# A change to a kernel

A Trainium2 kernel in raw Bass. Each change is traced through the code before it is run; then its result is given, and at the end why.

## The inputs

From the reference program:

~~~python
kernel_name = 'mk_conv_preact_d1_conv_nchw128_79d41f'
_drawn_inputs = setup_inputs
def setup_inputs(seed: int = 0):
    np.random.seed(seed)
    _w = jnp.asarray
    def _rec_inputs():
        import jax
        import jax.numpy as jnp
        _gk = jax.random.key(seed)
        x = -8.268e-05 + 0.9999 * jax.random.normal(jax.random.fold_in(_gk, 1), (8, 128, 224, 224), jnp.float32)
        return x
    x = _rec_inputs()
    def _L0_conv_setup():
        import jax, jax.numpy as jnp
        import numpy as np
        WS = 7
        NUM_HEADS = 4
        key = jax.random.key(seed)
        k1, k2, k3 = jax.random.split(key, 3)
        B, C, H, W = (8, 128, 224, 224)
        x = jax.random.normal(k1, (B, C, H, W), dtype=jnp.float32)
        w_qkv = jax.random.normal(k2, (3 * C, C), dtype=jnp.float32) * C ** (-0.5)
        w_proj = jax.random.normal(k3, (C, C), dtype=jnp.float32) * C ** (-0.5)
        return {'x': x, 'w_qkv': w_qkv, 'w_proj': w_proj}
    _L0_conv_all = _L0_conv_setup()
    _L0_conv_in = {k: v for k, v in _L0_conv_all.items() if k in ('w_qkv', 'w_proj', )}
    del _L0_conv_all
    return {
        "x": x,
        "L0_conv_w_qkv": _L0_conv_in["w_qkv"],
        "L0_conv_w_proj": _L0_conv_in["w_proj"],
    }
def setup_inputs(seed=0):
    import zlib
    import numpy as np
    out = dict(_drawn_inputs(seed))
    spreads = {}
    factors = {}
    for name, (base, spread) in spreads.items():
        noise = np.random.default_rng([zlib.crc32(name.encode()), seed]).standard_normal(out[name].shape)
        drawn = base * np.exp(spread * noise) if base else spread * noise
        out[name] = jnp.asarray(drawn.astype(out[name].dtype))
    for name, factor in factors.items():
        out[name] = (out[name] * factor).astype(out[name].dtype)
    return out
~~~

## The kernel

This version passes the check below. Lines that stand in the diff are not repeated here, as marked.

~~~python
import concourse.bass as bass
from concourse import mybir
from contextlib import ExitStack
def window_attention_groupnorm_kernel(nc, x, w_qkv_t, w_proj_t, group_mean, out):
    FP32 = mybir.dt.float32
    ALU = mybir.AluOpType
    ACT = mybir.ActivationFunctionType
    AX = mybir.AxisListType
    B, C, H, W = x.shape
    WS = 7
    N = WS * WS
    NH = 4
    HD = C // NH
    SCALE = HD ** -0.5
    EPS = 1e-5
    GP = 64
    P = 128
    assert C == P and H % WS == 0 and W % WS == 0
    STRIPS = H // WS
    STRIP = WS * W
# ... lines 21 to 44 stand in the diff
            return ctx.enter_context(nc.sbuf_tensor(name, shape, FP32))
        def pb(name, shape):
            return ctx.enter_context(nc.psum_tensor(name, shape, FP32))
        def sem(name):
# ... lines 49 to 100 stand in the diff
        s_s = sem("scores_ready")
        s_max = sem("max_ready")
        s_sub = sem("max_subtracted")
# ... lines 104 to 116 stand in the diff
        def wait_alone(eng, *waits):
# ... lines 118 to 412 stand in the diff
    from concourse.bass_utils import run_bass_kernel_spmd
    nc = bacc.Bacc("TRN2", target_bir_lowering=False, num_devices=1)
    arrays = {
        "x": np.ascontiguousarray(x),
        "w_qkv_t": np.ascontiguousarray(np.asarray(L0_conv_w_qkv).T),
        "w_proj_t": np.ascontiguousarray(np.asarray(L0_conv_w_proj).T),
        "group_mean": np.kron(np.eye(32, dtype=np.float32), np.full((4, 4), 0.25, np.float32)),
    }
    dt = mybir.dt.float32
    args = [nc.dram_tensor(n, a.shape, dt, kind="ExternalInput").ap() for n, a in arrays.items()]
    out = nc.dram_tensor("out", arrays["x"].shape, dt, kind="ExternalOutput").ap()
    window_attention_groupnorm_kernel(nc, *args, out)
    r = run_bass_kernel_spmd(nc, [arrays], core_ids=[0])
    return r.results[0]["out"]
~~~

## The check

Each version is built for the chip and then run in the instruction-level simulator with its race detector on. The run must end, and the outputs must be finite and agree with the reference within bounds. A version can fail by a data race, a semaphore race, a deadlock, NaN or inf, wrong values, a read of memory that it has not written, or a refusal by the build. The simulator fills memory that was never written with NaN and refuses most reads of bytes that still belong to an earlier tile. The race detector takes semaphore waits and drains, with what follows from them, as order. Queue order serves between TensorE's matmuls and transposes, except in the row-tile case below; on another engine it does not order a compute instruction's write after an earlier compute instruction's read, whatever the distance. It also counts as data races, when nothing orders them, two engines on one PSUM bank and 32-partition quadrant, reads included; two matmuls from different row tiles of one tiling mode into one bank and quadrant; and two Pool instructions in which different Q7 cores both read or both write the same 16 partitions, the cores being counted from each operand's start partition. A wait on an engine's compute instruction covers its earlier compute instructions. Most reads of SBUF or PSUM bytes last written under another tensor's name are refused, padding included.

## Change 1, to the kernel above

~~~diff
--- before.py
+++ after.py
@@ -21,24 +21,23 @@
     OCT = 8
     PAIRS = OCT // 2
     OPS = W // WS // OCT
-    OW = OCT * WS
     TOK = OCT * N
-    COLS = PAIRS * N
-    NSTRIP = B * STRIPS
-    NOCT = NSTRIP * OPS
     SLOTS = 2
     BODY = SLOTS * OPS
-    ITERS = NSTRIP // SLOTS
+    IPI = STRIPS // SLOTS
+    NOCT = B * STRIPS * OPS
     BANK = 512
-    RING = 4
-    SCH = 2 * STRIP
+    PAIR_COLS = BANK // 2
+    VRING = 4
+    SBUFS = 2
+    BN = 448
+    SCH = BODY * BN
     SN = H * W // SCH
-    SBUFS = 4
-    BN = 448
-    BNS = SCH // BN
+    LAST_STATS = IPI - 1
+    assert SN * SCH == H * W and SN < LAST_STATS + 1 and SN % SBUFS == 0
     x_strip = x.rearrange("b c (s r) w -> b c s (r w)", r=WS)
     out_strip = out.rearrange("b c (s r) w -> b c s (r w)", r=WS)
-    x_chunk = x.rearrange("b c (s r) w -> b c s (r w)", r=2 * WS)
+    x_chunk = x.rearrange("b c h w -> b c (h w)").rearrange("b c (n k) -> b c n k", k=SCH)
     ctx = ExitStack()
     with ctx:
         def sb(name, shape):
@@ -49,52 +48,54 @@
             return ctx.enter_context(nc.semaphore(name))
         w_qkv = sb("w_qkv", [P, 3 * C])
         w_proj = sb("w_proj", [P, C])
-        gmat = sb("gmat", [P, P])
+        group = sb("group", [P, P])
         x_stat = sb("x_stat", [P, SBUFS, SCH])
-        bn = sb("bn", [P, SN * BNS, 6])
+        bn = sb("bn", [P, SN * BODY, 6])
         mv = sb("mv", [P, 2])
-        mv_all = sb("mv_all", [P, 2, B])
-        gmean = sb("gmean", [P, B])
-        dev = sb("dev", [P, B])
-        dev2 = sb("dev2", [P, B])
-        spread = sb("spread", [P, B])
-        gvar = sb("gvar", [P, B])
-        minus_half = sb("minus_half", [P, B])
-        rstd = sb("rstd", [P, B])
-        gm_rstd = sb("gm_rstd", [P, B])
-        coef_all = sb("coef_all", [P, B, 2])
-        coef = sb("coef", [P, SLOTS, 2])
+        gmean = sb("gmean", [P, 1])
+        dev = sb("dev", [P, 1])
+        dev2 = sb("dev2", [P, 1])
+        spread = sb("spread", [P, 1])
+        gvar = sb("gvar", [P, 1])
+        minus_half = sb("minus_half", [P, 1])
+        gm_rstd = sb("gm_rstd", [P, 1])
+        coef_next = sb("coef_next", [P, 2])
+        coef = sb("coef", [P, 2])
         x_in = sb("x_in", [P, SLOTS, STRIP])
         x_out = sb("x_out", [P, SLOTS, STRIP])
         xn = sb("xn", [P, 2, OCT, GP])
-        qk = sb("qk", [P, 2, 2, OCT, GP])
-        v_sb = sb("v_sb", [P, RING, PAIRS, C])
-        att = sb("att", [P, RING, NH, COLS])
-        smax = sb("smax", [P, COLS])
-        half = sb("half", [P, 2, COLS])
-        den = sb("den", [P, 2, COLS])
-        lden = sb("lden", [P, COLS])
-        rden = sb("rden", [P, 2, COLS])
-        ao = sb("ao", [P, 2, OCT, N])
-        ps_all = pb("ps_all", [P, 8, BANK])
-        ps_s = ps_all[:, 0:4, 0:COLS]
-        VB, KB, QB, OB = 4, 5, 6, 7
+        keys = sb("keys", [P, 2, OCT, GP])
+        queries = sb("queries", [P, 2, OCT, NH, N])
+        values = sb("values", [P, VRING, PAIRS, C])
+        att = sb("att", [P, 2, PAIRS, NH, N])
+        smax = sb("smax", [P, PAIRS, N])
+        half = sb("half", [P, PAIRS, 2, N])
+        den = sb("den", [P, 2, PAIRS, N])
+        rden = sb("rden", [P, PAIRS, N])
+        attended = sb("attended", [P, 2, OCT, N])
+        ps_s = pb("ps_scores", [P, PAIRS, PAIR_COLS])
+        ps_v = pb("ps_v", [P, PAIRS, C])
+        ps_k = pb("ps_k", [P, BANK])
+        ps_q = pb("ps_q", [P, BANK])
+        ps_o = pb("ps_attended", [P, 2, BANK])
+        ps_p = pb("ps_projected", [P, BANK])
+        GCOL = BANK - 1
+        scores_ps = ps_s[:, :, 0:NH * N].rearrange("p a (h n) -> p a h n", h=NH)
         s_w = sem("weights_loaded")
         s_passed = sem("waits_passed")
-        s_xs = [sem(f"stat_loaded{i}") for i in range(SBUFS)]
+        s_pad = sem("pads_zeroed")
+        s_xs = [sem(f"stat_chunk_loaded{i}") for i in range(SBUFS)]
         s_bn = sem("bn_done")
-        s_agg = sem("bn_aggregated")
-        s_mv = sem("mean_var_kept")
-        s_gm = sem("group_mean_ready")
-        s_c = sem("coef_steps_dve")
-        s_gv = sem("group_var_ready")
-        s_cp = sem("coef_steps_pool")
-        s_pad = sem("pads_zeroed")
+        s_mv = sem("channel_stats_ready")
+        s_gm = sem("group_mean_in_psum")
+        s_c = sem("group_steps_done")
+        s_gv = sem("group_var_in_psum")
+        s_cp = sem("coef_steps_done")
         s_x = [sem(f"strip_loaded{i}") for i in range(SLOTS)]
         s_st = [sem(f"strip_stored{i}") for i in range(SLOTS)]
-        s_cc = sem("coef_chosen")
         s_xn = sem("normalised")
-        s_qk_ps = sem("qk_in_psum")
+        s_q_ps = sem("q_in_psum")
+        s_k_ps = sem("k_in_psum")
         s_v_ps = sem("v_in_psum")
         s_qk = sem("qk_copied")
         s_v = sem("v_copied")
@@ -104,13 +105,14 @@
         s_e = sem("exp_ready")
         s_half = sem("half_sums_ready")
         s_den = sem("denominator_ready")
-        s_ln = sem("log_ready")
         s_r = sem("reciprocal_ready")
         s_a = sem("weights_normalised")
         s_o_ps = sem("attended_in_psum")
         s_o = sem("attended_copied")
         s_p = sem("projected")
         s_res = sem("residual_added")
+        GROUP_STEPS = 5
+        COEF_STEPS = 4
         def need(eng, semaphore, value):
             if not isinstance(value, int) or value > 0:
                 eng.wait_ge(semaphore, value)
@@ -118,295 +120,340 @@
             for semaphore, value in waits:
                 need(eng, semaphore, value)
             eng.sem_inc(s_passed, 1)
-        def iterations(eng, body):
-            body(0)
-            with eng.Fori(1, ITERS - 1) as i:
-                body(i)
-            body(ITERS - 1)
         def octet_pixels(buffer, slot, o):
             part = buffer[:, slot, :].rearrange("p (r w c) -> p w r c", r=WS, c=WS)
             return part[:, o * OCT:(o + 1) * OCT, :, :]
+        def ahead(i, o, by):
+            return i + (o + by) // BODY, (o + by) % BODY
+        def number(i, o):
+            return i * BODY + o
         block = ctx.enter_context(nc.Block())
         @block.sync
         def _(sp):
+            def one(view, b, s):
+                if isinstance(b, int) and isinstance(s, int):
+                    return view[b, :, s, :]
+                pick = lambda v: slice(v, v + 1) if isinstance(v, int) else bass.ds(v, 1)
+                return view[pick(b), :, pick(s), :].rearrange("a c s w -> (a c s) w")
+            def load(b, s, slot):
+                sp.dma_start(x_in[:, slot, :], one(x_strip, b, s)).then_inc(s_x[slot], 16)
+            def stat_load(b, n, buf):
+                need(sp, s_bn, (b * SN + n - SBUFS + 1))
+                sp.dma_start(x_stat[:, buf, :], one(x_chunk, b, n)).then_inc(s_xs[buf], 16)
+            def iteration(b, j, next_strips):
+                for slot in range(SLOTS):
+                    sp.wait_ge(s_res, number(b * IPI + j, (slot + 1) * OPS))
+                    sp.dma_start(one(out_strip, b, j * SLOTS + slot),
+                                 x_out[:, slot, :]).then_inc(s_st[slot], 16)
+                    if next_strips:
+                        load(next_strips[0], next_strips[1] + slot, slot)
+            def image(b, last=False):
+                with sp.Fori(0, SN // SBUFS - 1) as turn:
+                    for k in range(SBUFS):
+                        j = turn * SBUFS + k
+                        iteration(b, j, (b, j * SLOTS + SLOTS))
+                        if not last:
+                            stat_load(b + 1, j + SBUFS, k)
+                for j in range(SN - SBUFS, IPI - 1):
+                    iteration(b, j, (b, j * SLOTS + SLOTS))
+                if not last:
+                    iteration(b, IPI - 1, (b + 1, 0))
+                else:
+                    iteration(b, IPI - 1, None)
             sp.dma_start(w_qkv[:, :], w_qkv_t).then_inc(s_w, 16)
             sp.dma_start(w_proj[:, :], w_proj_t).then_inc(s_w, 16)
-            sp.dma_start(gmat[:, :], group_mean).then_inc(s_w, 16)
-            def stat_load(b, n):
-                sp.dma_start(x_stat[:, n % SBUFS, :], x_chunk[b, :, n, :]
-                             if isinstance(b, int) else
-                             x_chunk[bass.ds(b, 1), :, n, :].rearrange("a c w -> (a c) w")
-                             ).then_inc(s_xs[n % SBUFS], 16)
+            sp.dma_start(group[:, :], group_mean).then_inc(s_w, 16)
             for n in range(SN):
-                if n >= SBUFS:
-                    sp.wait_ge(s_bn, n - SBUFS + 1)
-                stat_load(0, n)
-            with sp.Fori(1, B) as b:
-                for n in range(SN):
-                    sp.wait_ge(s_bn, b * SN + (n - SBUFS + 1))
-                    stat_load(b, n)
-            def at(view, s):
-                if isinstance(s, int):
-                    return view[s // STRIPS, :, s % STRIPS, :]
-                return view[bass.ds(s // STRIPS, 1), :, bass.ds(s % STRIPS, 1), :].rearrange(
-                    "a c s w -> (a c s) w")
-            def load(s, slot):
-                sp.dma_start(x_in[:, slot, :], at(x_strip, s)).then_inc(s_x[slot], 16)
-            def body(i):
-                for slot in range(SLOTS):
-                    s = i * SLOTS + slot
-                    sp.wait_ge(s_res, s * OPS + OPS)
-                    sp.dma_start(at(out_strip, s), x_out[:, slot, :]).then_inc(s_st[slot], 16)
-                    if not (isinstance(i, int) and i == ITERS - 1):
-                        load(s + SLOTS, slot)
+                stat_load(0, n, n % SBUFS)
             for slot in range(SLOTS):
-                load(slot, slot)
-            iterations(sp, body)
+                load(0, slot, slot)
+            for n in range(SBUFS):
+                stat_load(1, n, n)
+            image(0)
+            with sp.Fori(1, B - 1) as b:
+                for n in range(SBUFS):
+                    stat_load(b + 1, n, n)
+                image(b)
+            image(B - 1, last=True)
             for slot in range(SLOTS):
-                sp.wait_ge(s_st[slot], 16 * ITERS)
+                sp.wait_ge(s_st[slot], 16 * B * IPI)
         @block.gpsimd
         def _(pool):
             pool.memset(xn[:, :, :, :], 0.0).then_inc(s_pad, 1)
-            pool.memset(qk[:, :, :, :, :], 0.0).then_inc(s_pad, 1)
+            pool.memset(keys[:, :, :, :], 0.0).then_inc(s_pad, 1)
+            pool.memset(queries[:, :, :, :, :], 0.0).then_inc(s_pad, 1)
             pool.memset(minus_half[:, :], -0.5).then_inc(s_pad, 1)
-            pool.wait_ge(s_pad, 3)
-            pool.wait_ge(s_c, 5)
-            pool.tensor_tensor(rstd[:, :], gvar[:, :], minus_half[:, :], ALU.pow).then_inc(s_cp, 1)
-            pool.wait_ge(s_cp, 1)
-            pool.tensor_tensor(gm_rstd[:, :], gmean[:, :], rstd[:, :], ALU.mult).then_inc(s_cp, 1)
-            pool.tensor_copy(coef_all[:, :, 0], rstd[:, :]).then_inc(s_cp, 1)
-            pool.wait_ge(s_cp, 3)
-            pool.tensor_scalar(coef_all[:, :, 1], gm_rstd[:, :], -1.0, 0.0, ALU.mult,
-                               ALU.add).then_inc(s_cp, 1)
-            pool.wait_ge(s_cp, 4)
-            def choose_coef(i, slot):
-                s = i * SLOTS + slot
-                b = s // STRIPS
-                src = coef_all[:, b, :] if isinstance(b, int) else \
-                    coef_all[:, bass.ds(b, 1), :].rearrange("p a t -> p (a t)")
-                pool.tensor_copy(coef[:, slot, :], src).then_inc(s_cc, 1)
-                pool.wait_ge(s_cc, s + 1)
-            def normalise(i, o, slot_iter):
-                slot = o // OPS
-                if o % OPS == 0:
-                    choose_coef(i, slot)
-                    pool.wait_ge(s_x[slot], 16 * i + 16)
-                g = i * BODY + o
-                wait_alone(pool, (s_v_ps, g - 1))
+            pool.wait_ge(s_pad, 4)
+            def coefficients(b):
+                done = b * (COEF_STEPS + 1)
+                pool.wait_ge(s_c, b * GROUP_STEPS + GROUP_STEPS)
+                pool.tensor_tensor(coef_next[:, 0:1], gvar[:, :], minus_half[:, :],
+                                   ALU.pow).then_inc(s_cp, 1)
+                pool.wait_ge(s_cp, done + 1)
+                pool.tensor_tensor(gm_rstd[:, :], gmean[:, :], coef_next[:, 0:1],
+                                   ALU.mult).then_inc(s_cp, 1)
+                wait_alone(pool, (s_cp, done + 2))
+                pool.tensor_scalar(coef_next[:, 1:2], gm_rstd[:, :], -1.0, 0.0, ALU.mult,
+                                   ALU.add).then_inc(s_cp, 2)
+            def choose(b):
+                pool.wait_ge(s_cp, b * (COEF_STEPS + 1) + COEF_STEPS)
+                pool.tensor_copy(coef[:, :], coef_next[:, :]).then_inc(s_cp, 1)
+                wait_alone(pool, (s_cp, b * (COEF_STEPS + 1) + COEF_STEPS + 1))
+            def normalise(i, o):
+                g = number(i, o)
+                wait_alone(pool, (s_x[o // OPS], 16 * i + 16), (s_v_ps, g - 1))
                 dst = xn[:, o % 2, :, 0:N].rearrange("p w (r c) -> p w r c", r=WS)
-                pool.tensor_scalar(dst, octet_pixels(x_in, slot, o % OPS), coef[:, slot, 0:1],
-                                   coef[:, slot, 1:2], ALU.mult, ALU.add).then_inc(s_xn, 1)
+                pool.tensor_scalar(dst, octet_pixels(x_in, o // OPS, o % OPS), coef[:, 0:1],
+                                   coef[:, 1:2], ALU.mult, ALU.add).then_inc(s_xn, 1)
             def sum_heads(i, o):
-                g = i * BODY + o
-                a = att[:, o % RING, :, :]
+                g = number(i, o)
+                a = att[:, o % 2, :, :, :]
                 pool.wait_ge(s_e, g + 1)
-                pool.tensor_tensor(half[:, :, :], a[:, 0:2, :], a[:, 2:4, :],
+                pool.tensor_tensor(half[:, :, :, :], a[:, :, 0:2, :], a[:, :, 2:4, :],
                                    ALU.add).then_inc(s_half, 1)
                 pool.wait_ge(s_half, g + 1)
-                pool.tensor_tensor(den[:, o % 2, :], half[:, 0, :], half[:, 1, :],
+                pool.tensor_tensor(den[:, o % 2, :, :], half[:, :, 0, :], half[:, :, 1, :],
                                    ALU.add).then_inc(s_den, 1)
-            def body(i):
+            def iteration(i, next_image=None, last=False):
                 for o in range(BODY):
-                    if not (isinstance(i, int) and i == ITERS - 1 and o >= BODY - 2):
-                        if o + 2 < BODY:
-                            normalise(i, o + 2, i)
-                        else:
-                            normalise(i + 1, o + 2 - BODY, i)
+                    ni, no = ahead(i, o, 2)
+                    if no == 0 and next_image is not None:
+                        choose(next_image)
+                    if not (last and o + 2 >= BODY):
+                        normalise(ni, no)
                     sum_heads(i, o)
-            normalise(0, 0, 0)
-            normalise(0, 1, 0)
-            iterations(pool, body)
+            coefficients(0)
+            choose(0)
+            normalise(0, 0)
+            normalise(0, 1)
+            def image(b, last=False):
+                with pool.Fori(0, LAST_STATS) as j:
+                    iteration(b * IPI + j)
+                if last:
+                    iteration(b * IPI + IPI - 1, last=True)
+                else:
+                    coefficients(b + 1)
+                    iteration(b * IPI + IPI - 1, next_image=b + 1)
+            with pool.Fori(0, B - 1) as b:
+                image(b)
+            image(B - 1, last=True)
         @block.scalar
         def _(act):
-            def copy_qkv(i, o):
-                g = i * BODY + o
-                act.wait_ge(s_qk_ps, g + 1)
-                src = ps_all[:, KB:QB + 1, 0:TOK].rearrange("p b (w n) -> p b w n", n=N)
-                act.activation(qk[:, o % 2, :, :, 0:N], src, ACT.Copy).then_inc(s_qk, 1)
-                act.wait_ge(s_v_ps, g + 1)
-                act.activation(v_sb[:, o % RING, :, :],
-                               ps_all[:, VB, :].rearrange("p (a c) -> p a c", a=PAIRS),
-                               ACT.Copy).then_inc(s_v, 1)
+            def copy_qk(i, o):
+                g = number(i, o)
+                act.wait_ge(s_q_ps, g + 1)
+                for h in range(NH):
+                    rows = slice(h * HD, (h + 1) * HD)
+                    act.activation(queries[rows, o % 2, :, h, :],
+                                   ps_q[rows, 0:TOK].rearrange("p (w n) -> p w n", n=N), ACT.Copy)
+                act.wait_ge(s_k_ps, g + 1)
+                act.activation(keys[:, o % 2, :, 0:N],
+                               ps_k[:, 0:TOK].rearrange("p (w n) -> p w n", n=N),
+                               ACT.Copy).then_inc(s_qk, 1)
+            def copy_v(i, o):
+                act.wait_ge(s_v_ps, number(i, o) + 1)
+                act.activation(values[:, o % VRING, :, :], ps_v[:, :, :], ACT.Copy).then_inc(s_v, 1)
             def exp(i, o):
-                g = i * BODY + o
-                a = att[:, o % RING, :, :]
-                act.wait_ge(s_sub, g + 1)
+                a = att[:, o % 2, :, :, :]
+                act.wait_ge(s_sub, number(i, o) + 1)
                 act.activation(a, a, ACT.Exp, scale=SCALE).then_inc(s_e, 1)
-            def reciprocal(i, o):
-                g = i * BODY + o
-                act.wait_ge(s_den, g + 1)
-                act.activation(lden[:, :], den[:, o % 2, :], ACT.Ln).then_inc(s_ln, 1)
-                act.wait_ge(s_ln, g + 1)
-                act.activation(rden[:, o % 2, :], lden[:, :], ACT.Exp, scale=-1.0).then_inc(s_r, 1)
             def copy_attended(i, o):
-                g = i * BODY + o
-                act.wait_ge(s_o_ps, g + 1)
-                src = ps_all[:, QB:OB + 1, 0:COLS].rearrange("p j (a n) -> p j a n", n=N)
-                dst = ao[:, o % 2, :, :].rearrange("p (a j) n -> p j a n", j=2)
+                act.wait_ge(s_o_ps, number(i, o) + 1)
+                src = ps_o[:, :, 0:PAIRS * N].rearrange("p j (a n) -> p j a n", n=N)
+                dst = attended[:, o % 2, :, :].rearrange("p (a j) n -> p j a n", j=2)
                 act.activation(dst, src, ACT.Copy).then_inc(s_o, 1)
-            def step(i, o, first=False, last=False):
-                if not last:
-                    copy_qkv(*((i, o + 1) if o + 1 < BODY else (i + 1, 0)))
-                before = (i, o - 1) if o else (i - 1, BODY - 1)
-                if not first:
-                    reciprocal(*before)
-                exp(i, o)
-                if not first:
-                    copy_attended(*before)
-            def body(i):
-                whole = isinstance(i, int)
+            def iteration(i, first=False, last=False):
                 for o in range(BODY):
-                    step(i, o, whole and i == 0 and o == 0, whole and i == ITERS - 1 and o == BODY - 1)
-            act.wait_ge(s_pad, 3)
-            copy_qkv(0, 0)
-            iterations(act, body)
-            reciprocal(ITERS - 1, BODY - 1)
-            copy_attended(ITERS - 1, BODY - 1)
+                    following = not (last and o == BODY - 1)
+                    if following:
+                        copy_qk(*ahead(i, o, 1))
+                    exp(i, o)
+                    if following:
+                        copy_v(*ahead(i, o, 1))
+                    if not (first and o == 0):
+                        copy_attended(*ahead(i, o, -1))
+            act.wait_ge(s_pad, 4)
+            copy_qk(0, 0)
+            copy_v(0, 0)
+            iteration(0, first=True)
+            with act.Fori(1, B * IPI - 1) as i:
+                iteration(i)
+            iteration(B * IPI - 1, last=True)
+            copy_attended(B * IPI - 1, BODY - 1)
         @block.tensor
         def _(pe):
-            pe.wait_ge(s_w, 48)
-            pe.wait_ge(s_mv, B)
-            pe.matmul(ps_all[:, 0, 0:B], gmat[:, :], mv_all[:, 0, :], start=True,
-                      stop=True).then_inc(s_gm, 1)
-            pe.wait_ge(s_c, 4)
-            pe.matmul(ps_all[:, 1, 0:B], gmat[:, :], spread[:, :], start=True,
-                      stop=True).then_inc(s_gv, 1)
-            pe.wait_ge(s_c, 5)
+            def group_means(b, projected):
+                wait_alone(pe, (s_mv, b + 1), (s_res, projected))
+                pe.matmul(ps_p[:, GCOL:GCOL + 1], group[:, :], mv[:, 0:1], start=True,
+                          stop=True).then_inc(s_gm, 1)
+                pe.wait_ge(s_c, b * GROUP_STEPS + GROUP_STEPS - 1)
+                pe.matmul(ps_p[:, GCOL:GCOL + 1], group[:, :], spread[:, :], start=True,
+                          stop=True).then_inc(s_gv, 1)
+                wait_alone(pe, (s_c, b * GROUP_STEPS + GROUP_STEPS))
             def project_qkv(i, o):
-                g = i * BODY + o
+                g = number(i, o)
                 tokens = xn[:, o % 2, :, 0:N]
                 pe.wait_ge(s_xn, g + 1)
-                need(pe, s_o, g - 2)
-                pe.matmul(ps_all[:, QB, 0:TOK], w_qkv[:, 0:C], tokens, start=True, stop=True)
-                need(pe, s_res, g - 3)
-                pe.matmul(ps_all[:, KB, 0:TOK], w_qkv[:, C:2 * C], tokens, start=True,
-                          stop=True).then_inc(s_qk_ps, 1)
+                need(pe, s_qk, g)
+                pe.matmul(ps_q[:, 0:TOK], w_qkv[:, 0:C], tokens, start=True,
+                          stop=True).then_inc(s_q_ps, 1)
+                pe.matmul(ps_k[:, 0:TOK], w_qkv[:, C:2 * C], tokens, start=True,
+                          stop=True).then_inc(s_k_ps, 1)
                 need(pe, s_v, g)
                 for a in range(PAIRS):
                     pair = xn[:, o % 2, 2 * a:2 * a + 2, :].rearrange("p j n -> p (j n)")
-                    mm = pe.matmul(ps_all[:, VB, a * C:(a + 1) * C], pair, w_qkv[:, 2 * C:3 * C],
+                    mm = pe.matmul(ps_v[:, a, :], pair, w_qkv[:, 2 * C:3 * C],
                                    start=True, stop=True)
                 mm.then_inc(s_v_ps, 1)
             def scores(i, o):
-                g = i * BODY + o
+                g = number(i, o)
                 pe.wait_ge(s_qk, g + 1)
                 need(pe, s_sub, g)
-                for a in range(PAIRS):
-                    for j in range(2):
-                        for h in range(NH):
-                            rows = slice(h * HD, (h + 1) * HD)
-                            mm = pe.matmul(ps_s[j * GP:(j + 1) * GP, h, a * N:(a + 1) * N],
-                                           qk[rows, o % 2, 0, 2 * a + j, :],
-                                           qk[rows, o % 2, 1, 2 * a + j, 0:N],
-                                           start=True, stop=True)
+                for w in range(OCT):
+                    a, j = w // 2, w % 2
+                    mm = pe.matmul(ps_s[j * GP:(j + 1) * GP, a, 0:NH * N],
+                                   keys[:, o % 2, w, :],
+                                   queries[:, o % 2, w, :, :].rearrange("p h n -> p (h n)"),
+                                   start=True, stop=True)
                 mm.then_inc(s_s, 1)
             def attend(i, o):
-                g = i * BODY + o
-                wait_alone(pe, (s_a, g + 1), (s_qk, NOCT if isinstance(g, int) and g == NOCT - 1 else g + 2),
-                           (s_o, g))
+                g = number(i, o)
+                wait_alone(pe, (s_a, g + 1), (s_o, g))
                 for a in range(PAIRS):
                     for h in range(NH):
                         for j in range(2):
                             rows = slice(j * GP, j * GP + N)
-                            mm = pe.matmul(ps_all[h * HD:(h + 1) * HD, OB if j else QB,
-                                                  a * N:(a + 1) * N],
-                                           v_sb[rows, o % RING, a, h * HD:(h + 1) * HD],
-                                           att[rows, o % RING, h, a * N:(a + 1) * N],
+                            mm = pe.matmul(ps_o[h * HD:(h + 1) * HD, j, a * N:(a + 1) * N],
+                                           values[rows, o % VRING, a, h * HD:(h + 1) * HD],
+                                           att[rows, o % 2, a, h, :],
                                            start=True, stop=True)
                 mm.then_inc(s_o_ps, 1)
             def project(i, o):
-                g = i * BODY + o
+                g = number(i, o)
                 pe.wait_ge(s_o, g + 1)
                 need(pe, s_res, g)
-                pe.matmul(ps_all[:, KB, 0:TOK], w_proj[:, :], ao[:, o % 2, :, :], start=True,
+                pe.matmul(ps_p[:, 0:TOK], w_proj[:, :], attended[:, o % 2, :, :], start=True,
                           stop=True).then_inc(s_p, 1)
-            def step(i, o, g=None):
-                scores(i, o)
-                if g != NOCT - 1:
-                    project_qkv(*((i, o + 1) if o + 1 < BODY else (i + 1, 0)))
-                before = (i, o - 1) if o else (i - 1, BODY - 1)
-                before2 = (i, o - 2) if o >= 2 else (i - 1, BODY + o - 2)
-                if g is None or g >= 2:
-                    if g == NOCT - 1:
-                        pass
-                    pe.wait_ge(s_qk, i * BODY + o + (1 if g == NOCT - 1 else 2))
-                    project(*before2)
-                if g is None or g >= 1:
-                    attend(*before)
-            def body(i):
+            def iteration(i, first=False, last=False):
                 for o in range(BODY):
-                    step(i, o, i * BODY + o if isinstance(i, int) else None)
-            pe.wait_ge(s_pad, 3)
+                    scores(i, o)
+                    if not (last and o == BODY - 1):
+                        project_qkv(*ahead(i, o, 1))
+                    if not (first and o < 2):
+                        project(*ahead(i, o, -2))
+                    if not (first and o < 1):
+                        attend(*ahead(i, o, -1))
+            def image(b, first=False, last=False):
+                if first:
+                    iteration(b * IPI, first=True)
+                with pe.Fori(1 if first else 0, LAST_STATS) as j:
+                    iteration(b * IPI + j)
+                if not last:
+                    group_means(b + 1, number(b * IPI + IPI - 1, -2))
+                iteration(b * IPI + IPI - 1, last=last)
+            pe.wait_ge(s_w, 48)
+            pe.wait_ge(s_pad, 4)
+            group_means(0, 0)
             project_qkv(0, 0)
-            iterations(pe, body)
-            project(ITERS - 1, BODY - 2)
-            attend(ITERS - 1, BODY - 1)
-            project(ITERS - 1, BODY - 1)
+            image(0, first=True)
+            with pe.Fori(1, B - 1) as b:
+                image(b)
+            image(B - 1, last=True)
+            project(B * IPI - 1, BODY - 2)
+            attend(B * IPI - 1, BODY - 1)
+            project(B * IPI - 1, BODY - 1)
         @block.vector
         def _(dve):
-            def statistics(b):
-                for n in range(SN):
-                    dve.wait_ge(s_xs[n % SBUFS], 16 * (b * (SN // SBUFS) + n // SBUFS + 1))
-                    for m in range(BNS):
-                        ins = dve.bn_stats(bn[:, n * BNS + m, :],
-                                           x_stat[:, n % SBUFS, m * BN:(m + 1) * BN])
+            def count(b, j, o, buf):
+                if o == 0:
+                    dve.wait_ge(s_xs[buf], 16 * (b * (SN // SBUFS) + 1) + (j - buf) * (16 // SBUFS))
+                if isinstance(j, int):
+                    dst = bn[:, j * BODY + o, :]
+                else:
+                    dst = bn[:, bass.ds(j * BODY + o, 1), :].rearrange("p a t -> p (a t)")
+                ins = dve.bn_stats(dst, x_stat[:, buf, o * BN:(o + 1) * BN])
+                if o == BODY - 1:
                     ins.then_inc(s_bn, 1)
+            def channel_stats(b):
                 wait_alone(dve, (s_bn, b * SN + SN))
-                dve.bn_aggr(mv[:, :], bn[:, :, :].rearrange("p a b -> p (a b)")).then_inc(s_agg, 1)
-                dve.wait_ge(s_agg, b + 1)
-                dst = mv_all[:, :, b:b + 1] if isinstance(b, int) else mv_all[:, :, bass.ds(b, 1)]
-                dve.tensor_copy(dst, mv[:, :].rearrange("p (t a) -> p t a", a=1)).then_inc(s_mv, 1)
-            statistics(0)
-            with dve.Fori(1, B) as b:
-                statistics(b)
-            dve.wait_ge(s_gm, 1)
-            dve.tensor_copy(gmean[:, :], ps_all[:, 0, 0:B]).then_inc(s_c, 1)
-            dve.wait_ge(s_c, 1)
-            dve.wait_ge(s_mv, B)
-            dve.tensor_tensor(dev[:, :], mv_all[:, 0, :], gmean[:, :], ALU.subtract).then_inc(s_c, 1)
-            dve.wait_ge(s_c, 2)
-            dve.tensor_tensor(dev2[:, :], dev[:, :], dev[:, :], ALU.mult).then_inc(s_c, 1)
-            dve.wait_ge(s_c, 3)
-            dve.tensor_tensor(spread[:, :], mv_all[:, 1, :], dev2[:, :], ALU.add).then_inc(s_c, 1)
-            dve.wait_ge(s_gv, 1)
-            dve.tensor_scalar(gvar[:, :], ps_all[:, 1, 0:B], EPS, None, ALU.add).then_inc(s_c, 1)
+                dve.bn_aggr(mv[:, :], bn[:, :, :].rearrange("p a t -> p (a t)")).then_inc(s_mv, 1)
+            def group_stats(b):
+                done = b * GROUP_STEPS
+                dve.wait_ge(s_gm, b + 1)
+                dve.wait_ge(s_mv, b + 1)
+                dve.tensor_copy(gmean[:, :], ps_p[:, GCOL:GCOL + 1]).then_inc(s_c, 1)
+                dve.wait_ge(s_c, done + 1)
+                dve.tensor_tensor(dev[:, :], mv[:, 0:1], gmean[:, :], ALU.subtract).then_inc(s_c, 1)
+                dve.wait_ge(s_c, done + 2)
+                dve.tensor_tensor(dev2[:, :], dev[:, :], dev[:, :], ALU.mult).then_inc(s_c, 1)
+                dve.wait_ge(s_c, done + 3)
+                dve.tensor_tensor(spread[:, :], mv[:, 1:2], dev2[:, :], ALU.add).then_inc(s_c, 1)
+                dve.wait_ge(s_gv, b + 1)
+                dve.tensor_scalar(gvar[:, :], ps_p[:, GCOL:GCOL + 1], EPS, None,
+                                  ALU.add).then_inc(s_c, 1)
             def subtract_max(i, o):
-                g = i * BODY + o
+                g = number(i, o)
                 dve.wait_ge(s_s, g + 1)
-                dve.tensor_reduce(smax[:, :], ps_s.rearrange("p h n -> p n h"), AX.X,
+                dve.tensor_reduce(smax[:, :, :], scores_ps.rearrange("p a h n -> p a n h"), AX.X,
                                   ALU.max).then_inc(s_max, 1)
                 dve.wait_ge(s_max, g + 1)
-                dve.tensor_tensor(att[:, o % RING, :, :], ps_s,
-                                  smax[:, :].unsqueeze(1).broadcast_to([P, NH, COLS]),
+                dve.tensor_tensor(att[:, o % 2, :, :, :], scores_ps,
+                                  smax[:, :, :].unsqueeze(2).broadcast_to([P, PAIRS, NH, N]),
                                   ALU.subtract).then_inc(s_sub, 1)
             def normalise_weights(i, o):
-                g = i * BODY + o
-                a = att[:, o % RING, :, :]
+                g = number(i, o)
+                a = att[:, o % 2, :, :, :]
+                dve.wait_ge(s_den, g + 1)
+                dve.reciprocal(rden[:, :, :], den[:, o % 2, :, :]).then_inc(s_r, 1)
                 dve.wait_ge(s_r, g + 1)
-                dve.tensor_tensor(a, a, rden[:, o % 2, :].unsqueeze(1).broadcast_to([P, NH, COLS]),
+                dve.tensor_tensor(a, a, rden[:, :, :].unsqueeze(2).broadcast_to([P, PAIRS, NH, N]),
                                   ALU.mult).then_inc(s_a, 1)
             def add_residual(i, o):
-                g = i * BODY + o
                 slot = o // OPS
                 if o % OPS == 0:
                     need(dve, s_st[slot], 16 * i)
-                dve.wait_ge(s_p, g + 1)
-                src = ps_all[:, KB, 0:TOK].rearrange("p (w r c) -> p w r c", w=OCT, c=WS)
+                dve.wait_ge(s_p, number(i, o) + 1)
+                src = ps_p[:, 0:TOK].rearrange("p (w r c) -> p w r c", w=OCT, c=WS)
                 dve.tensor_tensor(octet_pixels(x_out, slot, o % OPS), src,
                                   octet_pixels(x_in, slot, o % OPS), ALU.add).then_inc(s_res, 1)
-            def step(i, o, g=None):
-                subtract_max(i, o)
-                if g is None or g >= 1:
-                    normalise_weights(*((i, o - 1) if o else (i - 1, BODY - 1)))
-                if g is None or g >= 2:
-                    add_residual(*((i, o - 2) if o >= 2 else (i - 1, BODY + o - 2)))
-            def body(i):
+            def iteration(i, stats=None, first=False):
                 for o in range(BODY):
-                    step(i, o, i * BODY + o if isinstance(i, int) else None)
-            iterations(dve, body)
-            normalise_weights(ITERS - 1, BODY - 1)
-            add_residual(ITERS - 1, BODY - 2)
-            add_residual(ITERS - 1, BODY - 1)
+                    if not (first and o < 1):
+                        normalise_weights(*ahead(i, o, -1))
+                    subtract_max(i, o)
+                    if not (first and o < 2):
+                        add_residual(*ahead(i, o, -2))
+                    if stats:
+                        count(*stats[:2], o, stats[2])
+            def image(b, first=False, last=False):
+                start = 0
+                if first:
+                    for j in range(SBUFS):
+                        iteration(b * IPI + j, (b + 1, j, j), first=j == 0)
+                    start = SBUFS
+                with dve.Fori(start // SBUFS, SN // SBUFS) as turn:
+                    for k in range(SBUFS):
+                        j = turn * SBUFS + k
+                        iteration(b * IPI + j, None if last else (b + 1, j, k))
+                if not last:
+                    channel_stats(b + 1)
+                for j in range(SN, LAST_STATS):
+                    iteration(b * IPI + j)
+                if not last:
+                    group_stats(b + 1)
+                iteration(b * IPI + IPI - 1)
+            for j in range(SN):
+                for o in range(BODY):
+                    count(0, j, o, j % SBUFS)
+            channel_stats(0)
+            group_stats(0)
+            image(0, first=True)
+            with dve.Fori(1, B - 1) as b:
+                image(b)
+            image(B - 1, last=True)
+            normalise_weights(B * IPI - 1, BODY - 1)
+            add_residual(B * IPI - 1, BODY - 2)
+            add_residual(B * IPI - 1, BODY - 1)
 def kernel(x, L0_conv_w_qkv, L0_conv_w_proj):
     import numpy as np
     import concourse.bacc as bacc
~~~

### Trace

1. The hunks, in order.
   - Constants: IPI=16, BODY=8, SCH=3584, SN=14, SBUFS=2, LAST_STATS=15; `x_chunk` is recut into 14 chunks.
   - Buffers: one-column statistics, split `keys`/`queries`, `values` ring 4, `att` 2 slots, separate PSUM tensors.
   - Semaphores: `s_q_ps`/`s_k_ps` split; `s_agg`, `s_cc`, `s_ln` removed.
   - SP: statistics loads interleaved with strips. Pool: per-image `coefficients`/`choose`. ScalarE: four query copies, no Ln. PE: `group_means` per image, full-K `scores`. DVE: `count` inside iterations, `reciprocal`, weights normalised before the next max.

2. Space and shapes. PSUM: `ps_scores` 4·256·4 = 4 KiB (2 banks), `ps_v`, `ps_k`, `ps_q`, `ps_projected` one each, `ps_attended` two, which is exactly 8. A pair starts at column 0 or 256 of its bank and takes 196, so no matmul crosses a bank. SBUF's largest item is `x_stat` at 28,672 bytes; the rest is far below the limit. 14·3584 = 50176 = H·W, and 14·8 = 112 rows of 448 fill `bn`.

3. Does the new `scores` give the same numbers? Pool zeroes `queries`, then ScalarE writes rows 32h..32h+31 only at head h. So `keys.T @ queries` over 128 rows sums only head h's channels in column block h. `keys` columns 49..63 stay zero, so M=64 writes all 128 partitions of `ps_s`, and `att` is finite everywhere. Both writers wait on `s_pad` 4. Bank row tiles: all scores use K=128. In `attend`, j=0 uses rows from 0 and bank 0, j=1 rows from 64 and bank 1, so different row tiles never share a bank.

4. Statistics ring. `stat_load` of image 1, n=0 needs `s_bn` ≥ 13, i.e. chunk 12, the last user of buffer 0. In image 0, trip j=0 loads chunk 2 after `s_bn` ≥ 15; DVE counts chunk 0 of image 1 in iteration 0. SP's turn loop runs 6 turns, j=0..11, loading chunks 2..13. `count` waits 16·(7b+1)+8(j−buf): b=1, j=13, buf=1 gives 224, equal to 7 loads for image 0 plus 7 for image 1 at 16 each. Counts agree.

5. Could the SP queue block a strip? SP iteration j first waits `s_res` 8j+8, which DVE reaches in iteration j+1 at o=1, after finishing the count of chunk j. The later `s_bn` wait is therefore already satisfied. Strip loads: Pool's `normalise(i+1,0)` at o=6 needs residual (i,3), done at DVE o=5; that needs only sums through o=4 and scores 5. `normalise(i,4)` at o=2 needs residual (i−1,7), done at DVE o=1. No cycle.

6. Group statistics and bank `ps_p`. PE enters `group_means(b+1)` after iteration 14, whose last projection is octet 8·15−3; it waits `s_res` ≥ 8·15−2, so DVE has left the bank. DVE copies the mean after `s_gm`; PE's second matmul waits `s_c` 5b+4 in its own index, covering that copy; PE then waits 5b+5 before any projection. Column 511 lies outside 0:392. The DVE side calls `group_stats` after iteration 14, having issued those residuals, so the two meet.

7. Does Pool starve that meeting? Its loop to j=14 has already normalised (15,0) and (15,1) and summed (14,7), all that PE and DVE need before the statistics. Then `coefficients(b+1)` waits `s_c` 5(b+1)+5. Count of `s_cp`: 1+1+2, then `choose` 1, total 5 per image; `choose` waits 5b+4. For b=0: 1, 2, 4, 5. Consistent.

8. Is `coef` overwritten while an earlier `normalise` reads it? `choose` at o=6 of iteration 15 follows `normalise(15,7)` at o=5, same engine. Between them `sum_heads(15,5)` waits on `s_half` from a later Pool instruction, which covers that read. Next-image writes of `gmean` and `gvar` by DVE come after Pool's readers: Pool waited on `s_cp` before `s_xn`, and PE carries that to `s_s`. `mv`: DVE's spread read is covered by `s_gv`, PE's by `s_gm`. `bn` is rewritten only after DVE's `s_mv` wait.

9. `att` shrank to 2 slots. `subtract_max(g)` overwrites octet g−2, which `attend(g−2)` reads, and no `s_o_ps` wait stands there. DVE waits `s_s` g+1; PE issues `attend(g−2)` in step g−1 before `scores(g)`. The Trainium skill's TensorE page states that matmuls start and complete in program order, so that wait covers it. Pool's reads of octet g−2 are covered by `s_den`.

10. Single buffers on DVE and Pool.
    - `smax`: `normalise_weights(g−1)` waits `s_den`, which descends through `s_e` from `s_sub` of g−1.
    - `rden`: the `s_max` wait in step g−1 covers the preceding multiply.
    - `half`: Pool waits `s_e` g+1, from `s_sub`, issued after DVE waited `s_den` of g−1.
    - `den`: the slot's previous reciprocal is covered by the same chain.

11. ScalarE. `copy_qk(g+1)` reuses the slot of g−1; `exp(g−1)` waited on `s_sub`, hence on those scores. Query copies carry no increment but precede the key copy whose `s_qk` covers them; PE waits `s_qk` g before rewriting `ps_q`/`ps_k`. `copy_v(g+1)` overwrites octet g−3; `copy_attended(g−2)` already waited on a later attend. `attended` slot: `s_o_ps` for g−1 follows `project(g−3)` in PE order. PE `project_qkv(g+1)` needs `s_v` g+1, given at ScalarE step g−1 after `exp(g−1)`, which needs of PE's work nothing later than scores g−1. Tail: attend 7, copy 7, project 7, residual 7, all issued on their engines.

12. Operands. Pool touches SBUF only; DVE instructions take one PSUM input each; access patterns have three free dimensions at most. The increment of 2 on `s_cp` is unusual: the skill's overview lists compute increments by 1, but gives no refusal of more, and the arithmetic fits 2.

13. Forecast: no fault found. The riskiest new access is the write of the two-slot `att` in `subtract_max`, closed by `dve.wait_ge(s_s, g + 1)` behind PE order. The remaining doubt is the builder's handling of nested-loop expressions and the increment of 2.

Verdict before the run: it passes the check (chance of passing: 88 in 100).

### Result

The version deadlocked.

~~~text
DeadlockException: Deadlock detected!
simulate(): machine quiescent with 10 timeline(s) still parked — deadlock:
  Core 0: DVE waits for SP, SP waits for DVE.
  The program has branches, so an instruction said to be still to come may never run.
  Core 0: DVE is stuck at I-6770 (FusedRegOps, just before kernel.py:374): stat_chunk_loaded0 (Sem103) is 224 and must be >= 240. SP I-234 (DMACopy, kernel.py:142) would add 16, but comes 6 instructions after I-216, where SP is stuck; 1 more instruction would add to it.
  Core 0: SP is stuck at I-216 (DMACopy, kernel.py:146): residual_added (Sem132) is 127 and must be >= 128. DVE I-5643 (TensorTensor, kernel.py:417) adds 1 on each pass of its loop, and DVE is stuck in that loop at I-6770; 65 more instructions would add to it.
  Core 0: ACT is stuck at I-1177 (Activation, kernel.py:259): max_subtracted (Sem123) is 129 and must be >= 130. DVE I-5639 (TensorTensor, kernel.py:400) adds 1 on each pass of its loop, and DVE is stuck in that loop at I-6770; 63 more instructions would add to it.
  Core 0: PE is stuck at I-2879 (EventSemaphore, just bef
~~~

## Trying a fix

DVE needs `stat_chunk_loaded0` at 240 but has 224. In `count` that is 16·(7·2+1): chunk 0 of image 2, at iteration 16, o=0. SP needs `residual_added` at 128 but has 127. That is `number(15, 8)`, before storing the last strip of image 0. Octet 127 is added at iteration 16, o=1, behind DVE's wait. The missing load, `stat_load(b + 1, n, n)` at the head of SP's image loop, stands after that store. So each waits for the other. The interleaving of statistics loads set this off; image 0 escaped because its two prefetches precede `image(0)`. ACT only waits on DVE; the PE line is cut. The prefetch must precede iteration `IPI - 1` at every image boundary. Moving it there keeps DVE's schedule. Image 6 needs no such prefetch, hence a separate call.

~~~diff
--- before.py
+++ after.py
@@ -148,5 +148,5 @@
                     if next_strips:
                         load(next_strips[0], next_strips[1] + slot, slot)
-            def image(b, last=False):
+            def image(b, last=False, prefetch=False):
                 with sp.Fori(0, SN // SBUFS - 1) as turn:
                     for k in range(SBUFS):
@@ -157,4 +157,7 @@
                 for j in range(SN - SBUFS, IPI - 1):
                     iteration(b, j, (b, j * SLOTS + SLOTS))
+                if prefetch:
+                    for n in range(SBUFS):
+                        stat_load(b + 2, n, n)
                 if not last:
                     iteration(b, IPI - 1, (b + 1, 0))
@@ -170,9 +173,8 @@
             for n in range(SBUFS):
                 stat_load(1, n, n)
-            image(0)
-            with sp.Fori(1, B - 1) as b:
-                for n in range(SBUFS):
-                    stat_load(b + 1, n, n)
-                image(b)
+            image(0, prefetch=True)
+            with sp.Fori(1, B - 2) as b:
+                image(b, prefetch=True)
+            image(B - 2)
             image(B - 1, last=True)
             for slot in range(SLOTS):
~~~

SP passes iteration 14 only when DVE is in iteration 15, after all 14 counts for the next image, so the moved loads' `s_bn` waits, at most 14(b+2), already hold. Both buffers then fill before DVE opens the next image. Images 2 to 7 are prefetched from images 0 to 5, so each buffer still gets seven loads per image. No memory is added. The remaining risk is a race or wrong value in later images that the deadlock hid. Chance of passing: 85 in 100.

The patched version passed the check.

The run confirms that the moved prefetch cures the deadlock and that no later image hid another fault; it was not run on a chip. No overlap and no part of the change is given up. The cause's "must precede iteration `IPI - 1`" is too strong: slot 0 of that iteration waits only for `number(15, 4)` = 124 in image 0, so preceding slot 1's wait is enough on SP's side. Nor is it ensured that both buffers "fill before DVE opens the next image": SP now issues both loads ahead of its store waits in iteration `IPI - 1`, but only the `s_xs` waits in `count` make DVE hold until the data has landed.

## Why change 1 failed

The rule comes from the code: DVE and SP each run their own instruction stream in order, so a load that one of them awaits has to stand ahead of any wait which the awaiting engine can satisfy only later.

Before the change, SP issued the statistics loads of all images ahead of every strip. DVE likewise finished all statistics before its first octet, so no such load stood behind an `s_res` wait.

A chip would be harmed: the waits are unsatisfiable there too, and the Trainium skill's hang page names such waits as a cause of hangs (not run).

The trace in hindsight. Step 5 failed. It asked whether SP could block, tested strips and statistics loads within one image, and closed with "No cycle". Step 4 checked the buffer-reuse waits and the totals: "Counts agree" holds, since 224 is right for image 1's last chunk on buffer 1, but totals say nothing about issue order.

Neither step took the first trip of image 1, where DVE's `count` asks for image 2's chunk 0. What holds for chunks 2 to 13 was left to stand for chunks 0 and 1, which are issued elsewhere.

Step 5 itself noted that the last residual comes at DVE o=1 of the next iteration. Setting this beside `if o == 0:` in `count`, and beside the place of `stat_load(b + 1, n, n)` after `image(0)`, would have shown the cycle. The remaining doubts of step 13, nested-loop expressions and the increment of 2, had no part in the failure, and the patched version passed with both in place.

To carry over. When a prefetch is interleaved with stores on one in-order queue, trace the first trip after each outer-loop boundary. Check that the prefetch is issued before any wait whose producer sits behind the consumer's wait for that prefetch.
